# A change to a kernel

A Trainium2 kernel in Tile. Each change is traced through the code before it is run; then its result is given, and at the end why.

## The inputs

The reference program's inputs, by name, type and shape:

~~~text
L0_attn_x: float32 [8, 256, 128]
L0_attn_Wq: float32 [1024, 128]
L0_attn_Wk: float32 [1024, 128]
L0_attn_Wv: float32 [2048, 128]
L0_attn_Wb: float32 [16, 128]
L0_attn_Wa: float32 [16, 128]
L0_attn_A_log: float32 [16]
L0_attn_dt_bias: float32 [16]
L0_attn_Wo: float32 [128, 2048]
L0_attn_conv_q: float32 [1024, 4]
L0_attn_conv_k: float32 [1024, 4]
L0_attn_conv_v: float32 [2048, 4]
L0_ffn_weight: float32 [128, 128]
L1_attn_wq: float32 [128, 128]
L1_attn_wk: float32 [32, 128]
L1_attn_wv: float32 [32, 128]
L1_attn_wo: float32 [128, 128]
L1_ffn_Wr: float32 [8, 128]
L1_ffn_Wg: float32 [8, 512, 128]
L1_ffn_Wu: float32 [8, 512, 128]
L1_ffn_Wd: float32 [8, 128, 512]
~~~

## The kernel

This version passes the check below. Parts that the changes do not touch are left out, as marked.

~~~python
from contextlib import ExitStack
import numpy as np
import concourse.bass as bass
import concourse.tile as tile
from concourse import mybir
from concourse._compat import with_exitstack
F32 = mybir.dt.float32
I32 = mybir.dt.int32
AF = mybir.ActivationFunctionType
ALU = mybir.AluOpType
AX = mybir.AxisListType
PSUM = bass.MemoryType.PSUM
DRAM = bass.MemoryType.DRAM
P = 128
B, T, D = 8, 256, 128
NT = B * T // P
H, DK, DV, KW = 16, 64, 128, 4
C = 64
NC = T // C
NPR = H // 2
HP = NPR // 2
NH = NPR // HP
S32 = 32
NKV, GS, HD = 4, 4, 8
E, DFF = 8, 512
NF = DFF // P
TS = T // P
LISTS = (12, 4)
NEG = -1e30
C_ID, C_LE, C_GT, C_ONE, C_CAUSAL = 0, 1, 2, 3, 4
C_LE64 = C_CAUSAL + 2
N_CONST = C_LE64 + 1
def constants():
# ... lines 34 to 47 left out
    eye = np.tile(np.eye(S32, dtype=np.float32).reshape(1, S32, S32), (P, 1, 1))
    return c, eye
L_LT, L_ONE, L_IOTA = 0, P, 2 * P
L_ID = L_IOTA + P
L_TRI = L_ID + NT
L_CUT = L_TRI + 2 * E * E
N_LISTS = L_CUT + NT
def lists():
    c = np.zeros((P, N_LISTS), np.float32)
    r = np.arange(P)
    c[:, L_LT : L_LT + P] = r[:, None] < r[None, :]
    c[:, L_ONE : L_ONE + P] = 1.0
    c[:, L_IOTA : L_IOTA + P] = r[None, :]
    c[:, L_ID : L_ID + NT] = P * np.arange(NT)[None, :] + r[:, None]
    e = np.arange(E)
    c[:, L_TRI : L_TRI + 2 * E * E] = np.stack([e[None, :] < e[:, None], e[None, :] <= e[:, None]]).reshape(-1)
    c[:, L_CUT : L_CUT + NT] = P * np.arange(NT)
    return c
def in_turns(*parts):
    parts = list(parts)
    while parts:
        for part in list(parts):
            try:
                next(part)
            except StopIteration:
                parts.remove(part)
        yield
@with_exitstack
def block_kernel(ctx: ExitStack, tc: tile.TileContext, a, out):
    nc = tc.nc
    mm = nc.tensor.matmul
    cp = ctx.enter_context(tc.tile_pool(name="const", bufs=1))
    x_in = a["x"].rearrange("(n p) d -> p n d", p=P)
    x_out = out.rearrange("(n p) d -> p n d", p=P)
    dram = ctx.enter_context(tc.tile_pool(name="dram", bufs=1, space=DRAM))
    x1 = dram.tile([P, NT, D], F32, name="x1")
    xTd = dram.tile([P, NT * P], F32, name="xTd")
    cst = cp.tile([P, N_CONST, P], F32, name="cst")
    nc.scalar.dma_start(cst, a["cst"])
    wab = cp.tile([P, 2, 2 * NPR], F32, name="wab")
    nc.scalar.dma_start(wab, a["wab"].rearrange("d p g i -> d p (g i)"))
    gate = cp.tile([P, 2, NPR], F32, name="gate")
# ... lines 90 to 92 left out
    conv = cp.tile([P, 32, KW], F32, name="conv")
    nc.sync.dma_start(conv, a["conv"])
    def const(i):
        return cst[:, i, :]
# ... lines 97 to 100 left out
    epsln = cp.tile([P, 1], F32, name="epsln")
    nc.gpsimd.memset(epsln, 1e-5)
    def over_heads(m):
        return m.unsqueeze(1).to_broadcast([P, 4, P])
    def over_cols(v, n=P):
        return v.unsqueeze(2).to_broadcast([P, v.shape[1], n])
    def layernorm(x, xn, sp, tag):
        n = x.shape[1]
        st = sp.tile([P, n, 6], F32, tag="ln_st", name=f"st{tag}")
        mv = sp.tile([P, n, 2], F32, tag="ln_mv", name=f"mv{tag}")
        rstd = sp.tile([P, n], F32, tag="ln_rstd", name=f"rstd{tag}")
        for j in range(n):
            nc.vector.bn_stats(st[:, j, :], x[:, j, :])
            nc.vector.bn_aggr(mv[:, j, :], st[:, j, :])
        nc.scalar.activation(rstd, mv[:, :, 1], AF.Sqrt, bias=epsln)
        nc.vector.reciprocal(rstd, rstd)
        for j in range(n):
            nc.vector.tensor_scalar(xn[:, j, :], x[:, j, :], mv[:, j, 0:1], rstd[:, j : j + 1], ALU.subtract, ALU.mult)
    gx = ExitStack()
    wp = gx.enter_context(tc.tile_pool(name="g_w", bufs=1))
    NBC = B * NC
    shape = [P, NBC, NPR]
    la = wp.tile(shape, F32, name="la")
    beta = wp.tile(shape, F32, name="beta")
    pin = wp.tile(shape, F32, name="pin")
    dec = wp.tile(shape, F32, name="dec")
    pend = wp.tile(shape, F32, name="pend")
    wo = wp.tile([P, H, D], F32, name="wo")
    with tc.tile_pool(name="g_ln", bufs=2) as lp, tc.tile_pool(name="g_lp", bufs=4, space=PSUM) as pp:
        x = lp.tile([P, NT, D], F32, name="x", bufs=1)
        xT = lp.tile([P, NT * P], F32, name="xT", bufs=1)
# ... lines 132 to 134 left out
        for q in range(4):
            cols = slice(512 * q, 512 * (q + 1))
            xn = lp.tile([P, 4, D], F32, tag="ln_xn", name=f"xna{q}")
            layernorm(x[:, 4 * q : 4 * q + 4, :], xn, lp, f"a{q}")
            ps = pp.tile([P, 4, P], F32, tag="ps", name=f"lnpsa{q}")
# ... lines 140 to 143 left out
        ps = pp.tile([P, NBC, 2 * NPR], F32, tag="ps", name="gateps")
# ... lines 145 to 148 left out
        z = lp.tile(shape, F32, tag="rla", name="gate_z")
        e = lp.tile(shape, F32, tag="dm", name="gate_e")
        u = lp.tile(shape, F32, tag="rla", name="gate_u")
        r = lp.tile(shape, F32, tag="dm", name="gate_r")
        negA = wp.tile([P, NPR], F32, name="negA")
        def over_chunks(v):
            return v.unsqueeze(1).to_broadcast(shape)
# ... lines 156 to 172 left out
        for lhsT, dst, name in ((le, pin, "pin"), (gt, dec, "dec"), (ones, pend, "pend")):
            ps = pp.tile(shape, F32, tag="ps", name=f"{name}ps")
            mm(ps, lhsT, la, start=True, stop=True)
            nc.scalar.activation(dst, ps, AF.Exp)
    with (
        gx,
        tc.tile_pool(name="g_s", bufs=2) as sp,
        tc.tile_pool(name="g_b", bufs=2) as bp,
        tc.tile_pool(name="g_g", bufs=2) as gp,
        tc.tile_pool(name="g_d", bufs=2, space=DRAM) as dp,
        tc.tile_pool(name="g_pa", bufs=2, space=PSUM) as pa,
        tc.tile_pool(name="g_pb", bufs=2, space=PSUM) as pb,
        tc.tile_pool(name="g_pc", bufs=1, space=PSUM) as pc,
        tc.tile_pool(name="g_pp", bufs=3, space=PSUM) as pp,
    ):
        mts = [wp.tile([P, NH, NC, HP, C], F32, name=f"mt{i}") for i in range(2)]
        for m in mts:
            nc.gpsimd.memset(m, 0.0)
        def projected(xT, step, i0, i1, dst, tag):
            w = sp.tile([P, 2, P], F32, tag="w", name=f"w{tag}", bufs=6)
            nc.sync.dma_start(w, a["wqkv"][step])
            ps = pa.tile([P, 2, T], F32, tag="pa", name=f"proj{tag}")
            y = sp.tile([P, 2, T], F32, tag="y", name=f"y{tag}")
            for j, i in enumerate((i0, i1)):
                mm(ps[:, j, :], w[:, j, :], xT, start=True, stop=True)
            for j, i in enumerate((i0, i1)):
                nc.scalar.activation(y[:, j, :], ps[:, j, :], AF.Copy, scale=conv[:, i, KW - 1 : KW])
                for s in range(1, KW):
# ... lines 201 to 207 left out
                    )
            if len(dst.shape) == 4:
                y = y.rearrange("p h (c t) -> p h c t", t=C)
            nc.scalar.activation(dst, y, AF.Silu)
        def rsqrt(dst, src, tag):
            t = bp.tile(list(src.shape), F32, tag="rsq", name=f"rsq{tag}")
            bits = dst.bitcast(I32)
            nc.vector.tensor_scalar(bits, src.bitcast(I32), 1, None, ALU.logical_shift_right)
            nc.vector.tensor_scalar(bits, bits, -1.0, float(0x5F3759DF), ALU.mult, ALU.add)
            for _ in range(3):
                nc.vector.tensor_tensor(t, dst, dst, ALU.mult)
                nc.vector.scalar_tensor_tensor(t, t, -0.5, src, ALU.mult, ALU.mult)
                nc.vector.scalar_tensor_tensor(dst, t, 1.5, dst, ALU.add, ALU.mult)
        def rows(h):
            return slice(C * h, C * h + C)
        def quad(h, k):
            return slice(C * h + S32 * k, C * h + S32 * k + S32)
        def channels(b, kq):
            xT = bp.tile([P, T], F32, tag="xT", name=f"xT{b}")
            nc.sync.dma_start(xT, xTd[:, b * T : (b + 1) * T])
            nrm = bp.tile([P, 2, NC, NPR], F32, tag="nrm", name=f"nrm{b}")
            for n in range(NH):
                ps = pb.tile([P, 2 * T], F32, tag="ps", name=f"nr{b}_{n}")
                for i in range(HP):
                    dst = kq[n][:, i]
                    projected(xT, HP * n + i, NPR + HP * n + i, HP * n + i, dst, f"{b}_{n}_{i}")
                    sq = sp.tile([P, 2 * T], F32, tag="sq", name=f"sq{b}_{n}_{i}")
                    nc.scalar.activation(sq, dst.rearrange("p s t -> p (s t)"), AF.Square)
                    mm(ps[S32 * i : S32 * i + S32, :], heads, sq, start=True, stop=True)
                nr = sp.tile([P, 2, T], F32, tag="nr", name=f"nr{b}_{n}", bufs=1)
                nc.scalar.copy(nr.rearrange("p s t -> p (s t)"), ps)
                nps = pb.tile([P, 2, NC, HP], F32, tag="ps", name=f"nps{b}_{n}")
                for s in range(2):
                    for c in range(NC):
                        for h in range(2):
                            mm(
                                nps[rows(h), s, c, :],
                                nr[:, s, c * C : (c + 1) * C],
                                pick[:, h, :],
                                start=True,
                                stop=True,
                            )
                hs = slice(n * HP, (n + 1) * HP)
                nc.vector.tensor_scalar(nrm[:, :, :, hs], nps, 1e-12, None, ALU.max)
            return xT, nrm
        def values(b, xT, vt, rn):
            for i in range(NPR):
                vT = sp.tile([P, NC, 2, C], F32, tag="vT", name=f"vT{b}_{i}")
                dst = vT.rearrange("p c h t -> p h c t")
                projected(xT, NPR + i, 2 * NPR + 2 * i, 2 * NPR + 2 * i + 1, dst, f"v{b}_{i}")
                ps = pa.tile([P, NC, DV], F32, tag="pa", name=f"vps{b}_{i}")
                for c in range(NC):
                    nc.tensor.transpose(ps[:, c, :], vT[:, c].rearrange("p h t -> p (h t)"), ident)
                nc.vector.tensor_tensor(vt[i // HP][:, :, i % HP, :], ps, over_cols(rn[:, :, i], DV), ALU.mult)
        def chunks(b, kq, nrm, mt):
            bc = slice(b * NC, (b + 1) * NC)
            small = [P, NC, NPR]
            r2 = bp.tile(small, F32, tag="r2", name=f"r2{b}")
            rn = bp.tile(small, F32, tag="rn", name=f"rn{b}")
            rsqrt(rn, nrm[:, 0], f"k{b}")
            nc.vector.tensor_tensor(r2, rn, rn, ALU.mult)
            nbr = bp.tile(small, F32, tag="nbr", name=f"nbr{b}")
            nc.vector.scalar_tensor_tensor(nbr, beta[:, bc], -1.0, r2, ALU.mult, ALU.mult)
            nbp = bp.tile(small, F32, tag="nbp", name=f"nbp{b}")
            nc.vector.tensor_tensor(nbp, nbr, pin[:, bc], ALU.mult)
            nbh = bp.tile([P, NH, NC, HP], F32, tag="nbh", name=f"nbh{b}")
            nc.gpsimd.tensor_copy(nbh.rearrange("p n c i -> p c n i"), nbr.rearrange("p c (n i) -> p c n i", i=HP))
            nlt = bp.tile([P, NH, NC, HP, C], F32, tag="nlt", name=f"nlt{b}")
            at = {}
            for c in range(NC):
                tag = f"{b}_{c}"
                cols = slice(c * C, (c + 1) * C)
                rla = gp.tile([P, NPR, C], F32, tag="rla", name=f"rla{tag}", bufs=1)
                nc.gpsimd.tensor_tensor(
                    rla,
                    le64.unsqueeze(1).to_broadcast([P, NPR, C]),
                    over_cols(la[:, b * NC + c, :], C),
                    ALU.mult,
                )
                ps = pb.tile([P, NPR, C], F32, tag="ps", name=f"G{tag}")
                mm(ps, gt, rla, start=True, stop=True)
                dm = gp.tile([P, NPR, C], F32, tag="dm", name=f"dm{tag}")
                nc.scalar.activation(dm, ps, AF.Exp)
                dz = gp.tile([P, NPR, C], F32, tag="dz", name=f"dz{tag}", bufs=1)
                nc.gpsimd.tensor_tensor(dz, dm, le64.unsqueeze(1).to_broadcast([P, NPR, C]), ALU.mult)
                for n in range(NH):
                    ps = pb.tile([P, HP, 2, C], F32, tag="ps", name=f"kk{tag}_{n}")
                    for i in range(HP):
                        for h in range(2):
                            mm(
                                ps[rows(h), i],
                                kq[n][rows(h), i, 0, cols],
                                kq[n][rows(h), i, :, cols],
                                start=True,
                                stop=True,
                            )
                    hs = slice(n * HP, (n + 1) * HP)
                    nc.vector.tensor_tensor(nlt[:, n, c], ps[:, :, 0, :], dm[:, hs], ALU.mult)
                    at[c, n] = bp.tile([P, HP, C], F32, tag="at", name=f"at{tag}_{n}", bufs=16)
                    nc.vector.tensor_tensor(at[c, n], ps[:, :, 1, :], dz[:, hs], ALU.mult)
                if c > 0:
                    ps = pb.tile([P, NPR, C], F32, tag="ps", name=f"pb{tag}")
                    mm(ps, ones, rla, start=True, stop=True)
                    pbs = gp.tile([P, NPR, C], F32, tag="pb", name=f"pb{tag}", bufs=1)
                    nc.scalar.activation(pbs, ps, AF.Exp)
# ... lines 313 to 316 left out
            ps = pc.tile([NC * NPR, P], F32, tag="ps", name=f"nbT{b}")
            nc.tensor.transpose(ps, nbh.rearrange("p n c i -> p (n c i)"), ident)
            nbT = gp.tile([NC * NPR, P], F32, tag="nbT", name=f"nbT{b}", bufs=1)
            nc.vector.tensor_copy(nbT, ps)
            nbd = gp.tile([P, S32], F32, tag="nbd", name=f"nbd{b}", bufs=1)
            raw = dp.tile([4, NC * NPR, S32, S32], F32, tag="raw", name=f"raw{b}")
# ... lines 323 to 329 left out
            nb = gp.tile([P, S32, S32], F32, tag="nb", name=f"nb{b}", bufs=1)
            nc.sync.dma_start(nb, raw.rearrange("k b j t -> (k b) j t"))
            nc.gpsimd.tensor_tensor(nb, nb, nbd.unsqueeze(1).to_broadcast([P, S32, S32]), ALU.mult)
            md = gp.tile([P, S32, S32], F32, tag="md", name=f"md{b}", bufs=1)
            nc.sync.dma_start(md, a["eye"])
            tmp = gp.tile([P, S32 * S32 // 4], F32, tag="tmp", name=f"tmp{b}", bufs=1)
            for s in range(S32 - 1):
                n, m = s + 1, S32 - 1 - s
                to = tmp[:, : n * m].rearrange("p (j t) -> p j t", t=m)
                nc.gpsimd.tensor_tensor(
                    to,
                    md[:, :n, s : s + 1].to_broadcast([P, n, m]),
                    nb[:, s : s + 1, s + 1 :].to_broadcast([P, n, m]),
                    ALU.mult,
                )
                nc.gpsimd.tensor_tensor(md[:, :n, s + 1 :], md[:, :n, s + 1 :], to, ALU.add)
            inv = dp.tile([4, NC * NPR, S32, S32], F32, tag="inv", name=f"inv{b}")
            nc.sync.dma_start(inv.rearrange("k b j t -> (k b) j t"), md)
# ... lines 348 to 353 left out
            m00 = gp.tile([P, NH, NC, HP, S32], F32, tag="nb", name=f"m00{b}", bufs=1)
# ... lines 355 to 357 left out
            for n in range(NH):
                ps = pc.tile([P, NC, HP, S32], F32, tag="ps", name=f"X{b}_{n}")
                for c in range(NC):
                    for i in range(HP):
                        for h in range(2):
                            mm(
                                ps[quad(h, 1), c, i],
                                nlt[quad(h, 0), n, c, i, S32:],
                                m00[quad(h, 0), n, c, i],
                                start=True,
                                stop=True,
                            )
                xs = gp.tile([P, NC, HP, S32], F32, tag="xs", name=f"xs{b}_{n}")
                for h in range(2):
                    q1 = quad(h, 1)
                    nc.vector.tensor_tensor(
                        xs[q1], ps[q1], nbh[q1, n].unsqueeze(3).to_broadcast([S32, NC, HP, S32]), ALU.mult
                    )
                ps = pc.tile([P, NC, HP, S32], F32, tag="ps", name=f"M{b}_{n}")
                for c in range(NC):
                    for i in range(HP):
                        for h in range(2):
                            mm(
                                ps[quad(h, 0), c, i],
                                xs[quad(h, 1), c, i],
                                mt[quad(h, 1), n, c, i, S32:],
                                start=True,
                                stop=True,
                            )
                for h in range(2):
                    q0 = quad(h, 0)
                    nc.scalar.copy(mt[q0, n, :, :, S32:], ps[q0])
            return at, rn, nbp
        def recurrence(b, kq, vt, nrm, mt, at, nbp):
            S = [None] * NH
            ss = bp.tile([P, NC, NPR], F32, tag="ss", name=f"ss{b}")
            for c in range(NC):
                for n in range(NH):
                    tag = f"{b}_{c}_{n}"
                    hs = slice(n * HP, (n + 1) * HP)
                    cols = slice(c * C, (c + 1) * C)
                    def pair_mm(ps, lhsT, rhs, more=None):
                        for i in range(HP):
                            for h in range(2):
                                mm(ps[rows(h), i], lhsT(i, rows(h)), rhs(i, rows(h)), start=True, stop=more is None)
                            if more is not None:
                                for h in range(2):
                                    mm(ps[rows(h), i], more[0](i, rows(h)), more[1](i, rows(h)), start=False, stop=True)
                    ps = pp.tile([P, HP, C], F32, tag="ps", name=f"kt{tag}")
                    pair_mm(
                        ps, lambda i, r: kq[n][r, i, 0, cols], lambda i, r: ident[r, r]
                    )
                    if c > 0:
                        kb = gp.tile([P, HP, C], F32, tag="kb", name=f"kb{tag}")
                        nc.vector.tensor_tensor(kb, ps, over_cols(nbp[:, c, hs], C), ALU.mult)
                    if c + 1 < NC:
                        kd = gp.tile([P, HP, C], F32, tag="kd", name=f"kd{tag}")
                        nc.vector.tensor_tensor(kd, ps, over_cols(dec[:, b * NC + c, hs], C), ALU.mult)
                    state = None
                    if c > 0:
                        ps = pp.tile([P, HP, C], F32, tag="ps", name=f"Y{tag}")
                        pair_mm(ps, lambda i, r: kb[r, i], lambda i, r: mt[r, n, c, i])
                        yn = gp.tile([P, HP, C], F32, tag="yn", name=f"yn{tag}")
# ... lines 421 to 423 left out
                    ps = pp.tile([P, HP, DV], F32, tag="ps", name=f"W{tag}")
                    pair_mm(ps, lambda i, r: mt[r, n, c, i], lambda i, r: vt[n][r, c, i], state)
                    ws = gp.tile([P, HP, DV], F32, tag="ws", name=f"ws{tag}", bufs=3)
                    nc.scalar.copy(ws, ps)
                    if c + 1 < NC:
                        s_out = gp.tile([P, HP, DV], F32, tag=f"S{n}", name=f"S{tag}")
                        ps = pp.tile([P, HP, DV], F32, tag="ps", name=f"Sp{tag}")
# ... lines 431 to 433 left out
                        else:
                            for i in range(HP):
                                h = n * HP + i
                                nc.vector.scalar_tensor_tensor(
# ... lines 438 to 441 left out
                                    ALU.mult,
                                    ALU.add,
                                )
                        S[n] = s_out
                    if c > 0:
                        state = (lambda i, r: kq[n][r, i, 1, cols], lambda i, r: s_in[r, i])
                    ps = pp.tile([P, HP, DV], F32, tag="ps", name=f"O{tag}")
                    pair_mm(ps, lambda i, r: at[c, n][r, i], lambda i, r: ws[r, i], state)
                    nc.scalar.copy(vt[n][:, c], ps)
                    sq = gp.tile([P, HP, DV], F32, tag="osq", name=f"osq{tag}", bufs=1)
                    nc.scalar.activation(sq, ps, AF.Square)
                    nc.vector.tensor_reduce(ss[:, c, hs], sq, AX.X, ALU.add)
            eps = bp.tile([P, NC, NPR], F32, tag="eps", name=f"eps{b}")
            nc.vector.tensor_scalar(eps, nrm[:, 1], 1e-6, None, ALU.mult)
            nc.vector.scalar_tensor_tensor(ss, ss, 1.0 / DV, eps, ALU.mult, ALU.add)
            rs = bp.tile([P, NC, NPR], F32, tag="rs", name=f"rs{b}")
            rsqrt(rs, ss, f"o{b}")
            xr = bp.tile([P, 2, D], F32, tag="xr", name=f"xr{b}")
            nc.sync.dma_start(xr, x_in[:, 2 * b : 2 * b + 2, :])
            for t in range(2):
                oT = {}
                yps = pp.tile([P, D], F32, tag="ps", name=f"yps{b}_{t}")
                for n in range(NH):
                    for par in range(2):
# ... lines 466 to 471 left out
                        ps = pp.tile([P, HP, P], F32, tag="ps", name=f"oTps{b}_{c}_{n}")
                        for i in range(HP):
                            nc.tensor.transpose(ps[:, i, :], o[:, i, :], ident)
                        oT[par, n] = gp.tile([P, HP, P], F32, tag="oT", name=f"oT{b}_{c}_{n}", bufs=3)
                        nc.vector.tensor_copy(oT[par, n], ps)
                    for h in range(2 * HP):
                        for par in range(2):
                            mm(
                                yps[rows(par), :],
                                oT[par, n][:, h // 2, rows(h % 2)],
                                wo[:, 2 * HP * n + h, :],
                                start=(n == 0 and h == 0),
                                stop=(n == NH - 1 and h == 2 * HP - 1),
                            )
                nc.vector.tensor_tensor(xr[:, t, :], yps, xr[:, t, :], ALU.add)
            nc.sync.dma_start(x1[:, 2 * b : 2 * b + 2, :], xr)
        before = None
        for b in range(B + 1):
            if b < B:
                kq = [bp.tile([P, HP, 2, T], F32, tag="kq", name=f"kq{b}_{n}", bufs=4) for n in range(NH)]
                xT, nrm = channels(b, kq)
                mt = mts[b % 2]
                parts = chunks(b, kq, nrm, mt)
            if before:
                recurrence(*before)
            if b < B:
                vt = [bp.tile([P, NC, HP, DV], F32, tag="vt", name=f"vt{b}_{n}", bufs=4) for n in range(NH)]
                values(b, xT, vt, parts[1])
                before = (b, kq, vt, nrm, mt, parts[0], parts[2])
    with (
        tc.tile_pool(name="t_w", bufs=1) as wp,
        tc.tile_pool(name="t_s", bufs=2) as sp,
        tc.tile_pool(name="t_pp", bufs=4, space=PSUM) as pp,
        tc.tile_pool(name="t_p2", bufs=2, space=PSUM) as p2,
    ):
        xb = [wp.tile([P, TS, D], F32, name=f"x{b}") for b in range(B)]
        for b in range(B):
            nc.sync.dma_start(xb[b], x1[:, TS * b : TS * b + TS, :])
        wf = wp.tile([P, D], F32, name="wf")
        nc.sync.dma_start(wf, a["wf"])
        wq = wp.tile([P, GS, P], F32, name="wq")
        nc.sync.dma_start(wq, a["wq1"])
        wk = wp.tile([P, P], F32, name="wk")
        nc.sync.dma_start(wk, a["wk1"])
        wv = wp.tile([P, NKV * HD], F32, name="wv")
        nc.sync.dma_start(wv, a["wv1"])
        wo1 = wp.tile([P, GS, D], F32, name="wo1")
        nc.sync.dma_start(wo1, a["wo1"])
        sel = wp.tile([P, NKV], F32, name="sel")
        nc.sync.dma_start(sel, a["sel"])
        wr = wp.tile([P, E], F32, name="wr")
        nc.sync.dma_start(wr, a["wr"])
        rank = wp.tile([P, E], F32, name="rank")
        nc.sync.dma_start(rank, a["rank"])
        lc = wp.tile([P, N_LISTS], F32, name="lc")
        nc.sync.dma_start(lc, a["lists"])
        wg = wp.tile([P, E * DFF], F32, name="wg")
        wu = wp.tile([P, E * DFF], F32, name="wu")
        wd = wp.tile([P, E * DFF], F32, name="wd")
# ... lines 531 to 535 left out
        sgn = wp.tile([P, D], F32, name="sgn")
        neg = wp.tile([P, D], F32, name="neg")
        nc.vector.tensor_scalar(sgn, wf, 0.0, None, ALU.is_gt)
        nc.vector.tensor_scalar(neg, wf, 0.0, None, ALU.is_lt)
        nc.vector.tensor_tensor(sgn, sgn, neg, ALU.subtract)
        causal = cst[:, C_CAUSAL : C_CAUSAL + 2, :].rearrange("p c t -> p (c t)")
        def normed(x, tag):
            xn = sp.tile([P, TS, D], F32, tag="xn", name=f"xn{tag}", bufs=3)
            layernorm(x, xn, sp, tag)
            ps = pp.tile([P, TS, P], F32, tag="ps", name=f"lnps{tag}")
            for j in range(TS):
                nc.tensor.transpose(ps[:, j, :], xn[:, j, :], ident)
            xT = sp.tile([P, T], F32, tag="xT", name=f"xT{tag}", bufs=3)
            nc.scalar.copy(xT, ps.rearrange("p n t -> p (n t)"))
            return xn, xT
        def scores(b, j, m0, nk, qT, kT):
            hb = GS // nk
            pss = [p2.tile([P, 2, hb, nk * P], F32, tag="p2", name=f"sc{b}_{j}_{m0}_{i}") for i in range(NKV // 2)]
            for m in range(hb):
                for g in range(NKV):
                    rows = slice(32 * g, 32 * g + HD)
                    mm(
                        pss[g // 2][:, g % 2, m],
                        qT[rows, m0 + m, j * P : (j + 1) * P],
                        kT[rows, : nk * P],
                        start=True,
                        stop=True,
                    )
            return pss
        def softmax(b, j, m0, nk, pss, va, cx):
            hb = GS // nk
            mask = causal[:, (2 - nk) * P :]
            low = sp.tile([P, NKV, hb], F32, tag="low", name=f"low{b}_{j}_{m0}")
            aT = []
            for g in range(NKV):
                tag = f"{b}_{j}_{m0}_{g}"
                sc = sp.tile([P, hb, nk * P], F32, tag="scs", name=f"scs{tag}", bufs=6)
                for m in range(hb):
                    lo = low[:, g, m : m + 1]
                    nc.vector.tensor_tensor_reduce(
                        sc[:, m], pss[g // 2][:, g % 2, m], mask, -(HD**-0.5), -NEG, ALU.add, ALU.min, lo
                    )
                    nc.scalar.activation(sc[:, m], sc[:, m], AF.Exp, bias=lo, scale=-1.0)
                tp = pp.tile([P, nk, hb, P], F32, tag="ps", name=f"tp{tag}")
# ... lines 580 to 582 left out
                aT.append(sp.tile([P, nk, hb, P], F32, tag="aT", name=f"aT{tag}", bufs=8))
# ... lines 584 to 587 left out
            av = pp.tile([P, hb, P], F32, tag="ps", name=f"av{b}_{j}_{m0}")
# ... lines 589 to 598 left out
        def finish(b, j, cx, x):
            dn = pp.tile([P, GS, NKV], F32, tag="ps", name=f"dn{b}_{j}")
            for m in range(GS):
                mm(dn[:, m, :], cx[:, m, :], sel, start=True, stop=True)
            rn = sp.tile([P, GS, NKV], F32, tag="rn", name=f"rn{b}_{j}")
            nc.vector.reciprocal(rn, dn)
            rd = sp.tile([P, GS, NKV, 32], F32, tag="rd", name=f"rd{b}_{j}")
            nc.gpsimd.tensor_copy(rd, rn.unsqueeze(3).to_broadcast([P, GS, NKV, 32]))
            db = pp.tile([P, GS, P], F32, tag="ps", name=f"db{b}_{j}")
            for m in range(GS):
                mm(db[:, m, :], rd[:, m].rearrange("p g r -> p (g r)"), ident, start=True, stop=True)
            nc.vector.tensor_tensor(cx, db, cx, ALU.mult)
            ps = pp.tile([P, D], F32, tag="ps", name=f"ao{b}_{j}")
            for m in range(GS):
                mm(ps, cx[:, m, :], wo1[:, m, :], start=(m == 0), stop=(m == GS - 1))
            nc.vector.tensor_tensor(x[:, j, :], ps, x[:, j, :], ALU.add)
        def attention(b):
            x = xb[b]
            _, xT = normed(x, f"f{b}")
            ps = pp.tile([P, TS, D], F32, tag="ps", name=f"sl{b}")
            for j in range(TS):
                mm(ps[:, j, :], xT[:, j * P : (j + 1) * P], sgn, start=True, stop=True)
            nc.vector.tensor_tensor(x, ps, x, ALU.add)
            yield
            _, xT = normed(x, f"t{b}")
            qT = sp.tile([P, GS, T], F32, tag="qT", name=f"qT{b}")
            kT = sp.tile([P, T], F32, tag="kT", name=f"kT{b}")
            for i in range(GS // 2):
                ps = pp.tile([P, 2, T], F32, tag="ps", name=f"q1_{b}_{i}")
                for m in range(2):
                    mm(ps[:, m, :], wq[:, 2 * i + m, :], xT, start=True, stop=True)
                nc.scalar.copy(qT[:, 2 * i : 2 * i + 2, :], ps)
            ps = pp.tile([P, T], F32, tag="ps", name=f"k1_{b}")
            mm(ps, wk, xT, start=True, stop=True)
            nc.vector.tensor_copy(kT, ps)
            va = sp.tile([P, TS, NKV, 32], F32, tag="va", name=f"va{b}")
            nc.gpsimd.memset(va, 0.0)
            nc.gpsimd.memset(va[:, :, :, HD : HD + 1], 1.0)
            ps = pp.tile([P, TS, NKV, HD], F32, tag="ps", name=f"v1_{b}")
            for j in range(TS):
                mm(ps[:, j], xT[:, j * P : (j + 1) * P], wv, start=True, stop=True)
            nc.vector.tensor_copy(va[:, :, :, 0:HD], ps)
            parts = [(j, m0, j + 1) for j in range(TS) for m0 in range(0, GS, GS // (j + 1))]
            pss = scores(b, *parts[0], qT, kT)
            yield
            for i, (j, m0, nk) in enumerate(parts):
                ahead = scores(b, *parts[i + 1], qT, kT) if i + 1 < len(parts) else None
                if m0 == 0:
                    cx = sp.tile([P, GS, P], F32, tag="cx", name=f"cx{b}_{j}", bufs=4)
                softmax(b, j, m0, nk, pss, va, cx)
                if m0 + GS // nk == GS:
                    finish(b, j, cx, x)
                pss = ahead
                yield
        class Tokens:
            def __init__(self, t0, n):
                self.t0, self.n, self.s = t0, n, t0
                self.kt = (2 * n * P + E * (P - 1)) // P
                self.xn = dram.tile([n * P, D], F32, name=f"xn{t0}")
                self.ys = dram.tile([self.kt * P, D], F32, name=f"ys{t0}")
                self.lg = wp.tile([P, n, E], F32, name=f"lg{t0}")
        def route(b, seg):
            xn, xT = normed(xb[b], f"e{b}")
            n = slice(TS * b - seg.t0, TS * b - seg.t0 + TS)
            nc.sync.dma_start(seg.xn.rearrange("(n p) d -> p n d", p=P)[:, n, :], xn)
            ps = pp.tile([P, TS, E], F32, tag="ps", name=f"lg{b}")
            for j in range(TS):
                mm(ps[:, j], xT[:, j * P : (j + 1) * P], wr, start=True, stop=True)
            nc.vector.tensor_copy(seg.lg[:, n, :], ps)
        def choose(seg):
            s, n = seg.s, seg.n
            def small(name):
                return wp.tile([P, n, E], F32, name=f"{name}{s}")
            def one(name):
                return wp.tile([P, n], F32, name=f"{name}{s}")
            lg, sc, rest, cand = seg.lg, small("r_sc"), small("r_rest"), small("r_cand")
            mx, den, top = one("r_mx"), one("r_den"), one("r_top")
            nc.vector.tensor_reduce(mx, lg, AX.X, ALU.max)
            nc.vector.tensor_tensor(sc, lg, over_cols(mx, E), ALU.subtract)
            nc.scalar.activation(sc, sc, AF.Exp)
            nc.vector.tensor_reduce(den, sc, AX.X, ALU.add)
            nc.vector.reciprocal(den, den)
            nc.vector.tensor_tensor(sc, sc, over_cols(den, E), ALU.mult)
            ranks = rank.unsqueeze(1).to_broadcast([P, n, E])
            score = [one("r_s0"), one("r_s1")]
            hit = seg.hit = wp.tile([P, 2, n, E], F32, name=f"hit{s}")
            seg.w = wp.tile([P, 2, n], F32, name=f"cw{s}")
            def first_max(src, best, dst):
                nc.vector.tensor_reduce(best, src, AX.X, ALU.max)
                nc.vector.tensor_tensor(cand, src, over_cols(best, E), ALU.is_equal)
                nc.vector.tensor_tensor(cand, cand, ranks, ALU.mult)
                nc.vector.tensor_reduce(top, cand, AX.X, ALU.max)
                nc.vector.tensor_tensor(dst, cand, over_cols(top, E), ALU.is_equal)
            first_max(sc, score[0], hit[:, 0])
            nc.vector.scalar_tensor_tensor(rest, hit[:, 0], -2.0, sc, ALU.mult, ALU.add)
            first_max(rest, score[1], hit[:, 1])
            nc.vector.tensor_tensor(den, score[0], score[1], ALU.add)
            nc.vector.tensor_scalar(den, den, float(np.finfo(np.float32).eps), None, ALU.add)
            nc.vector.reciprocal(den, den)
            for i in range(2):
                nc.vector.tensor_tensor(seg.w[:, i], score[i], den, ALU.mult)
        def make_lists(seg):
            s, n, kt, hit = seg.s, seg.n, seg.kt, seg.hit
            def tmp(name, shape, dtype=F32):
                return wp.tile([P] + shape, dtype, name=f"l_{name}{s}")
            both = tmp("both", [n, E])
            nc.vector.tensor_tensor(both, hit[:, 0], hit[:, 1], ALU.add)
            upto = tmp("upto", [n, E])
            nc.vector.tensor_copy(upto[:, 0], both[:, 0])
            for i in range(1, n):
                nc.vector.tensor_tensor(upto[:, i, :], upto[:, i - 1, :], both[:, i, :], ALU.add)
            lt, one, iota = (lc[:, i : i + P] for i in (L_LT, L_ONE, L_IOTA))
            ps = pp.tile([P, n + 1, E], F32, tag="ps", name=f"place{s}")
            mm(ps[:, n, :], one, upto[:, n - 1, :], start=True, stop=True)
            mm(ps[:, 0, :], lt, both[:, 0, :], start=True, stop=True)
            mm(ps[:, 1:n, :], one, upto[:, : n - 1, :], start=True, stop=False)
            mm(ps[:, 1:n, :], lt, both[:, 1:, :], start=False, stop=True)
            cut = tmp("cut", [E, n])
            nc.vector.tensor_tensor(
                cut,
                ps[:, n, :].unsqueeze(2).to_broadcast([P, E, n]),
                lc[:, L_CUT : L_CUT + n].unsqueeze(1).to_broadcast([P, E, n]),
                ALU.is_gt,
            )
            tiles = tmp("tiles", [E])
            nc.vector.tensor_reduce(tiles, cut, AX.X, ALU.add)
            tri = tmp("tri", [2, E, E])
            nc.vector.tensor_tensor(
                tri,
                lc[:, L_TRI : L_TRI + 2 * E * E].rearrange("p (a e f) -> p a e f", a=2, e=E),
                tiles.unsqueeze(1).unsqueeze(1).to_broadcast([P, 2, E, E]),
                ALU.mult,
            )
            first = tmp("first", [2, E])
            nc.vector.tensor_reduce(first, tri, AX.X, ALU.add)
            nc.vector.tensor_scalar(first[:, 0, :], first[:, 0, :], float(P), None, ALU.mult)
            place = tmp("place", [n, E])
            nc.vector.tensor_tensor(place, ps[:, :n, :], first[:, 0, :].unsqueeze(1).to_broadcast([P, n, E]), ALU.add)
            at2 = tmp("at2", [2, n, E])
            nc.vector.tensor_tensor(at2, hit, place.unsqueeze(1).to_broadcast([P, 2, n, E]), ALU.mult)
            pl = tmp("pl", [2 * n])
            nc.vector.tensor_reduce(pl, at2.rearrange("p c n e -> p (c n) e"), AX.X, ALU.add)
            seg.at = tmp("at", [2 * n], I32)
            nc.vector.tensor_copy(seg.at, pl)
            ti = tmp("ti", [2 * n], I32)
            nc.vector.tensor_scalar(ti, seg.at, 7, None, ALU.logical_shift_right)
            tf = tmp("tf", [2 * n])
            nc.vector.tensor_copy(tf, ti)
            row = tmp("row", [2 * n])
            nc.vector.scalar_tensor_tensor(row, tf, -float(P), pl, ALU.mult, ALU.add)
            inrow = tmp("inrow", [2 * n, P])
            nc.vector.tensor_tensor(inrow, over_cols(row), iota.unsqueeze(1).to_broadcast([P, 2 * n, P]), ALU.is_equal)
            intile = tmp("intile", [2, n, kt])
            flat = intile.rearrange("p c n k -> p (c n) k")
            nc.vector.tensor_tensor(
                flat, over_cols(tf, kt), iota[:, :kt].unsqueeze(1).to_broadcast([P, 2 * n, kt]), ALU.is_equal
            )
            ids = lc[:, L_ID : L_ID + n].unsqueeze(1).unsqueeze(3).to_broadcast([P, 2, n, kt])
            nc.vector.tensor_tensor(intile, intile, ids, ALU.mult)
            ps = pp.tile([P, kt], F32, tag="ps", name=f"token{s}")
            for c in range(2 * n):
                mm(ps, inrow[:, c, :], flat[:, c, :], start=(c == 0), stop=(c == 2 * n - 1))
            seg.tok = tmp("tok", [kt], I32)
            nc.vector.tensor_copy(seg.tok, ps)
            past = tmp("past", [kt, E])
            nc.vector.tensor_tensor(
                past,
                first[:, 1, :].unsqueeze(1).to_broadcast([P, kt, E]),
                iota[:, :kt].unsqueeze(2).to_broadcast([P, kt, E]),
                ALU.is_le,
            )
            ex = tmp("ex", [kt])
            nc.vector.tensor_reduce(ex, past, AX.X, ALU.add)
            nc.vector.tensor_scalar(ex, ex, float(E - 1), None, ALU.min)
            seg.ex = tmp("exi", [kt], I32)
            nc.vector.tensor_copy(seg.ex, ex)
        def experts(seg):
            s = seg.s
            def rows(k):
                tag = f"{s}_{k}"
                xs = sp.tile([P, D], F32, tag="xs", name=f"xs{tag}", bufs=8)
                nc.gpsimd.indirect_dma_start(
                    out=xs,
                    out_offset=None,
                    in_=seg.xn,
                    in_offset=bass.IndirectOffsetOnAxis(ap=seg.tok[:, k : k + 1], axis=0),
                )
                ps = pp.tile([P, P], F32, tag="ps", name=f"xsT{tag}")
                nc.tensor.transpose(ps, xs, ident)
                xsT = sp.tile([P, P], F32, tag="xsT", name=f"xsT{tag}", bufs=3)
                nc.scalar.copy(xsT, ps)
                ev = nc.values_load(
                    seg.ex[0:1, k : k + 1],
                    engines=[mybir.EngineType.PE],
                    min_val=0,
                    max_val=E - 1,
                    skip_runtime_bounds_check_because="at most E - 1 by the minimum that was taken",
                )
                return k, ev, xsT
            def hidden(k, ev, xsT):
                tag = f"{s}_{k}"
                ps = p2.tile([P, 2, DFF], F32, tag="p2", name=f"gu{tag}")
                for i, w in enumerate((wg, wu)):
                    mm(ps[:, i], xsT, w[:, bass.ds(ev * DFF, DFF)], start=True, stop=True)
                h = sp.tile([P, NF, P], F32, tag="h", name=f"h{tag}", bufs=3)
                hf = h.rearrange("p f t -> p (f t)")
                nc.scalar.activation(hf, ps[:, 0], AF.Relu)
                nc.vector.tensor_tensor(hf, ps[:, 1], hf, ALU.mult)
                return k, ev, h
            def output(k, ev, h):
                tag = f"{s}_{k}"
                ps = pp.tile([P, NF, P], F32, tag="ps", name=f"hTp{tag}")
                for f in range(NF):
                    nc.tensor.transpose(ps[:, f, :], h[:, f, :], ident)
                hT = sp.tile([P, NF, P], F32, tag="hT", name=f"hT{tag}", bufs=3)
                nc.scalar.copy(hT, ps)
                ps = pp.tile([P, D], F32, tag="ps", name=f"o{tag}")
                for f in range(NF):
                    mm(ps, hT[:, f, :], wd[:, bass.ds(ev * DFF + f * D, D)], start=(f == 0), stop=(f == NF - 1))
                y = sp.tile([P, D], F32, tag="y", name=f"y{tag}", bufs=4)
                nc.vector.tensor_copy(y, ps)
                nc.sync.dma_start(seg.ys[k * P : (k + 1) * P, :], y)
            stage = {}
            for i in range(seg.kt + 2):
                if i < seg.kt:
                    stage[i] = rows(i)
                if 0 <= i - 1 < seg.kt:
                    stage[i - 1] = hidden(*stage[i - 1])
                if 0 <= i - 2:
                    output(*stage.pop(i - 2))
                yield
        def combine(seg):
            for i in range(seg.n):
                b, j = divmod(seg.t0 + i, TS)
                for c in range(2):
                    y = sp.tile([P, D], F32, tag="yg", name=f"yg{b}_{j}_{c}", bufs=8)
                    nc.gpsimd.indirect_dma_start(
                        out=y,
                        out_offset=None,
                        in_=seg.ys,
                        in_offset=bass.IndirectOffsetOnAxis(ap=seg.at[:, c * seg.n + i : c * seg.n + i + 1], axis=0),
                    )
                    xt = xb[b][:, j, :]
                    nc.vector.scalar_tensor_tensor(xt, y, seg.w[:, c, i : i + 1], xt, ALU.mult, ALU.add)
                nc.sync.dma_start(x_out[:, seg.t0 + i, :], xb[b][:, j, :])
                yield
        def attended(bs, seg):
            for i in range(0, len(bs), 2):
                yield from in_turns(*(attention(b) for b in bs[i : i + 2]))
                for b in bs[i : i + 2]:
                    route(b, seg)
                yield
        work, late, t0 = iter(()), [], 0
        for n in LISTS:
            seg = Tokens(t0, n)
            for _ in attended(range(t0 // TS, (t0 + n) // TS), seg):
                for _ in range(2):
                    next(work, None)
            choose(seg)
            make_lists(seg)
            for _ in work:
                pass
            work = in_turns(experts(seg), *late)
            late = [combine(seg)]
            t0 += n
        for part in (work, *late):
            for _ in part:
                pass
def kernel(**inputs):
    import concourse.bacc as bacc
    from concourse.bass_utils import run_bass_kernel_spmd
    i = {k: np.asarray(v) for k, v in inputs.items()}
    def t(m):
        return np.swapaxes(m, -1, -2)
    wq1 = np.zeros((D, GS, NKV, 32), np.float32)
    wq1[..., :HD] = t(i["L1_attn_wq"]).reshape(D, NKV, GS, HD).transpose(0, 2, 1, 3)
    wk1 = np.zeros((D, NKV, 32), np.float32)
    wk1[..., :HD] = t(i["L1_attn_wk"]).reshape(D, NKV, HD)
    wo1 = np.zeros((NKV, 32, GS, D), np.float32)
    wo1[:, :HD] = t(i["L1_attn_wo"]).reshape(NKV, GS, HD, D).transpose(0, 2, 1, 3)
    sel = np.zeros((NKV, 32, NKV), np.float32)
    for g in range(NKV):
        sel[g, HD, g] = 1.0
    cst, eye = constants()
    arrays = {
        "x": i["L0_attn_x"].reshape(B * T, D),
        "cst": cst,
        "eye": eye,
        "wab": np.stack([t(i["L0_attn_Wa"]), t(i["L0_attn_Wb"])]).reshape(2, D, NPR, 2).transpose(1, 3, 0, 2),
        "A_log": i["L0_attn_A_log"].reshape(NPR, 2).T,
        "dt_bias": i["L0_attn_dt_bias"].reshape(NPR, 2).T,
        "conv": np.concatenate([i["L0_attn_conv_q"], i["L0_attn_conv_k"], i["L0_attn_conv_v"]])
        .reshape(32, P, KW)
        .transpose(1, 0, 2),
        "wqkv": np.concatenate(
            [
                np.stack([t(i["L0_attn_Wk"]).reshape(D, NPR, P), t(i["L0_attn_Wq"]).reshape(D, NPR, P)], axis=2),
                t(i["L0_attn_Wv"]).reshape(D, NPR, 2, DV),
            ],
            axis=1,
        ).transpose(1, 0, 2, 3),
        "wo": t(i["L0_attn_Wo"]).reshape(H, DV, D).transpose(1, 0, 2),
        "wf": t(i["L0_ffn_weight"]),
        "wq1": wq1.reshape(D, GS, P),
        "wk1": wk1.reshape(D, P),
        "wv1": t(i["L1_attn_wv"]),
        "wo1": wo1.reshape(P, GS, D),
        "sel": sel.reshape(P, NKV),
        "lists": lists(),
        "wr": t(i["L1_ffn_Wr"]),
        "rank": np.tile(np.arange(E, 0, -1, dtype=np.float32), (P, 1)),
        "wg": t(i["L1_ffn_Wg"]).transpose(1, 0, 2).reshape(D, E * DFF),
        "wu": t(i["L1_ffn_Wu"]).transpose(1, 0, 2).reshape(D, E * DFF),
        "wd": t(i["L1_ffn_Wd"]).reshape(E, NF, P, D).transpose(2, 0, 1, 3).reshape(P, E * DFF),
    }
    arrays = {f"in_{k}": np.ascontiguousarray(v) for k, v in arrays.items()}
    nc = bacc.Bacc("TRN2", target_bir_lowering=False, num_devices=1)
    aps = {
        k[3:]: nc.dram_tensor(k, v.shape, mybir.dt.from_np(v.dtype), kind="ExternalInput").ap()
        for k, v in arrays.items()
    }
    out = nc.dram_tensor("out_x", (B * T, D), F32, kind="ExternalOutput").ap()
    with tile.TileContext(nc) as tc:
        block_kernel(tc, aps, out)
    r = run_bass_kernel_spmd(nc, [arrays], core_ids=[0])
    return r.results[0]["out_x"].reshape(B, T, D)
~~~

## The check

Each version is built for the chip and then run in the instruction-level simulator with its race detector on. The run must end, and the outputs must be finite and agree with the reference within bounds. A version can fail by a data race, a semaphore race, a deadlock, NaN or inf, wrong values, a read of memory that it has not written, or a refusal by the build. The simulator fills memory that was never written with NaN and refuses most reads of bytes that still belong to an earlier tile. Tile gives a tile its slot at its first write; tiles of one tag take their slots in the order in which the code first writes them, while other ready work may be reordered; a deadlock over slots is found when the kernel is built.

## Change 1, to the kernel above

~~~diff
--- before.py
+++ after.py
@@ -689,14 +689,17 @@
                 nc.vector.tensor_tensor(cand, cand, ranks, ALU.mult)
                 nc.vector.tensor_reduce(top, cand, AX.X, ALU.max)
                 nc.vector.tensor_tensor(dst, cand, over_cols(top, E), ALU.is_equal)
+            yield
             first_max(sc, score[0], hit[:, 0])
             nc.vector.scalar_tensor_tensor(rest, hit[:, 0], -2.0, sc, ALU.mult, ALU.add)
             first_max(rest, score[1], hit[:, 1])
+            yield
             nc.vector.tensor_tensor(den, score[0], score[1], ALU.add)
             nc.vector.tensor_scalar(den, den, float(np.finfo(np.float32).eps), None, ALU.add)
             nc.vector.reciprocal(den, den)
             for i in range(2):
                 nc.vector.tensor_tensor(seg.w[:, i], score[i], den, ALU.mult)
+            yield
         def make_lists(seg):
             s, n, kt, hit = seg.s, seg.n, seg.kt, seg.hit
             def tmp(name, shape, dtype=F32):
@@ -713,6 +716,7 @@
             mm(ps[:, 0, :], lt, both[:, 0, :], start=True, stop=True)
             mm(ps[:, 1:n, :], one, upto[:, : n - 1, :], start=True, stop=False)
             mm(ps[:, 1:n, :], lt, both[:, 1:, :], start=False, stop=True)
+            yield
             cut = tmp("cut", [E, n])
             nc.vector.tensor_tensor(
                 cut,
@@ -736,7 +740,7 @@
             nc.vector.tensor_tensor(place, ps[:, :n, :], first[:, 0, :].unsqueeze(1).to_broadcast([P, n, E]), ALU.add)
             at2 = tmp("at2", [2, n, E])
             nc.vector.tensor_tensor(at2, hit, place.unsqueeze(1).to_broadcast([P, 2, n, E]), ALU.mult)
-            pl = tmp("pl", [2 * n])
+            pl = seg.pl = tmp("pl", [2 * n])
             nc.vector.tensor_reduce(pl, at2.rearrange("p c n e -> p (c n) e"), AX.X, ALU.add)
             seg.at = tmp("at", [2 * n], I32)
             nc.vector.tensor_copy(seg.at, pl)
@@ -746,6 +750,7 @@
             nc.vector.tensor_copy(tf, ti)
             row = tmp("row", [2 * n])
             nc.vector.scalar_tensor_tensor(row, tf, -float(P), pl, ALU.mult, ALU.add)
+            yield
             inrow = tmp("inrow", [2 * n, P])
             nc.vector.tensor_tensor(inrow, over_cols(row), iota.unsqueeze(1).to_broadcast([P, 2 * n, P]), ALU.is_equal)
             intile = tmp("intile", [2, n, kt])
@@ -759,7 +764,9 @@
             for c in range(2 * n):
                 mm(ps, inrow[:, c, :], flat[:, c, :], start=(c == 0), stop=(c == 2 * n - 1))
             seg.tok = tmp("tok", [kt], I32)
-            nc.vector.tensor_copy(seg.tok, ps)
+            seg.tokf = tmp("tokf", [kt])
+            nc.vector.tensor_copy(seg.tokf, ps)
+            nc.vector.tensor_copy(seg.tok, seg.tokf)
             past = tmp("past", [kt, E])
             nc.vector.tensor_tensor(
                 past,
@@ -772,6 +779,7 @@
             nc.vector.tensor_scalar(ex, ex, float(E - 1), None, ALU.min)
             seg.ex = tmp("exi", [kt], I32)
             nc.vector.tensor_copy(seg.ex, ex)
+            yield
         def experts(seg):
             s = seg.s
             def rows(k):
@@ -827,7 +835,14 @@
                 if 0 <= i - 2:
                     output(*stage.pop(i - 2))
                 yield
-        def combine(seg):
+        def combine(seg, after=None):
+            at = seg.at
+            if after is not None:
+                at = wp.tile([P, 2 * seg.n], I32, name=f"at_late{seg.s}")
+                nc.vector.scalar_tensor_tensor(
+                    seg.pl, after.tokf[:, 0:1].to_broadcast([P, 2 * seg.n]), 0.0, seg.pl, ALU.mult, ALU.add
+                )
+                nc.vector.tensor_copy(at, seg.pl)
             for i in range(seg.n):
                 b, j = divmod(seg.t0 + i, TS)
                 for c in range(2):
@@ -836,34 +851,43 @@
                         out=y,
                         out_offset=None,
                         in_=seg.ys,
-                        in_offset=bass.IndirectOffsetOnAxis(ap=seg.at[:, c * seg.n + i : c * seg.n + i + 1], axis=0),
+                        in_offset=bass.IndirectOffsetOnAxis(ap=at[:, c * seg.n + i : c * seg.n + i + 1], axis=0),
                     )
                     xt = xb[b][:, j, :]
                     nc.vector.scalar_tensor_tensor(xt, y, seg.w[:, c, i : i + 1], xt, ALU.mult, ALU.add)
                 nc.sync.dma_start(x_out[:, seg.t0 + i, :], xb[b][:, j, :])
                 yield
-        def attended(bs, seg):
-            for i in range(0, len(bs), 2):
-                yield from in_turns(*(attention(b) for b in bs[i : i + 2]))
-                for b in bs[i : i + 2]:
-                    route(b, seg)
-                yield
-        work, late, t0 = iter(()), [], 0
+        segs, t0 = [], 0
         for n in LISTS:
-            seg = Tokens(t0, n)
-            for _ in attended(range(t0 // TS, (t0 + n) // TS), seg):
-                for _ in range(2):
-                    next(work, None)
-            choose(seg)
-            make_lists(seg)
-            for _ in work:
-                pass
-            work = in_turns(experts(seg), *late)
-            late = [combine(seg)]
+            segs.append(Tokens(t0, n))
             t0 += n
-        for part in (work, *late):
-            for _ in part:
-                pass
+        def listed(i):
+            seg = segs[i]
+            yield from choose(seg)
+            yield from make_lists(seg)
+            parts = [experts(seg)]
+            if i:
+                parts.append(combine(segs[i - 1], segs[i]))
+            yield from in_turns(*parts)
+            if i + 1 == len(segs):
+                yield from combine(seg)
+        todo, active, hold = list(range(B)), [], 0
+        lists_left = list(range(len(segs)))
+        while todo or active:
+            if todo and hold <= 0 and sum(b is not None for b, _ in active) < 2:
+                active.append((todo[0], attention(todo.pop(0))))
+                hold = 3
+            hold -= 1
+            for b, part in list(active):
+                if next(part, part) is not part:
+                    continue
+                active.remove((b, part))
+                if b is None:
+                    continue
+                seg = segs[lists_left[0]]
+                route(b, seg)
+                if TS * (b + 1) == seg.t0 + seg.n:
+                    active.append((None, listed(lists_left.pop(0))))
 def kernel(**inputs):
     import concourse.bacc as bacc
     from concourse.bass_utils import run_bass_kernel_spmd
~~~

### Trace

**Step 1. The hunks, in order.**
- `choose` gains three `yield`s and becomes a generator. It touches the `wp` tiles `r_*`, `hit` and `cw`.
- `make_lists` gains `yield`s after the `place` matmuls (PSUM tag "ps" of `pp`), after `row`, and at the end.
- `pl` is kept as `seg.pl`. A new f32 tile `tokf` of width `kt` takes the PSUM result, and `tok` is now cast from it.
- `combine(seg, after=None)` may build `at_late` (I32, 2n wide) from `after.tokf[:, 0:1] * 0.0 + seg.pl`, and gathers from `seg.ys` through it.
- The driver changes. `attended`, `work`, `late` and the drain `for _ in work: pass` go. In come `segs`, `listed(i)`, and a loop over `todo`/`active` with `hold`.

**Step 2. New operands.** Does `tokf` have a writer before it is read? `nc.vector.tensor_copy(seg.tokf, ps)` follows the matmul loop over 2n columns, which covers all `kt` columns with start on c == 0 and stop on the last. `tok` then reads `tokf` in SBUF. In `combine`, in0 is a [P,1] slice broadcast to [P,2n], the scalar is 0.0, and in1 is `seg.pl` of width 2n. All are f32 in SBUF on VectorE. Token ids are finite, so the product is 0 and `pl` keeps its value. `at_late` is written in full by `tensor_copy(at, seg.pl)`. The `wp` growth is two `tokf` rows (31 and 15 floats) and one row of 24 ints, so no space sum is needed.

**Step 3. Lifetimes across the new yields.** Can the `place` tile lose its slot while suspended? It is a `pp` tile read by `cut` and `place` after the yield. Tile releases it after all its accessors, so a later "ps" tile waits for those reads. Those readers need only the place matmuls, `hit` and constants, and no later "ps" tile. No slot cycle comes from it.

**Step 4. Length of `attention`.** There is one yield after the `sgn` add and one after the first `scores`. Then `parts` is j=0, nk=1: m0=0; j=1, nk=2: m0=0 and 2. That is three parts and three yields, five in all, so the sixth `next` ends it.

**Step 5. The driver by hand.** A start sets `hold = 3` and each round subtracts one. b=0 starts in round 0, leaving hold at 2, then 1, then 0, and b=1 starts in round 3. b=0 ends in round 5. In round 6 only b=1 is active and hold is 0, so b=2 starts. Hence b starts in round 3b and ends in round 3b+5, in order.
- b=5 ends in round 20. `TS * (b + 1)` = 12 = 0 + 12, so `listed(0)` is appended and first advanced in round 21. `lists_left` is [1].
- b=6 ends in round 23 and is routed to `segs[1]`, with index TS*6 - 12 = 0.
- b=7 starts in round 21 and ends in round 26. 16 = 12 + 4, so `listed(1)` starts in round 27.

Each row goes to the right segment, and `seg.lg` is full before its `choose`. Routing order closes.

**Step 6. `listed(0)` by rounds.** `choose` takes three yields, rounds 21 to 23, and `make_lists` three, rounds 24 to 26. `kt` = (2·12·128 + 8·127)//128 = 4088//128 = 31. `experts(segs[0])` starts in round 27 with i=0. `rows(i)` runs in round 27+i, and `output(k)` in round 29+k:
- `output(0)` in round 29;
- `output(4)` in round 33;
- `output(15)` in round 44;
- `output(30)` in round 59.

**Step 7. `listed(1)` by rounds.** `choose` takes rounds 27 to 29 and `make_lists` 30 to 32. In round 33 `in_turns(experts(segs[1]), combine(segs[0], segs[1]))` begins. The body of `combine` first runs there, so `segs[1].tokf` and `segs[0].pl` exist. It handles one i per round, rounds 33 to 44.

**Step 8. Has `segs[0].ys` been written by round 33?** The only writer is `nc.sync.dma_start(seg.ys[k * P : (k + 1) * P, :], y)` in `output`. `listed(0)` stands ahead of `listed(1)` in `active`, so in round 33 outputs 0 to 4 have been issued in code order. That is rows 0 to 639 of 31·128 = 3968. The first gather of `combine` comes next, with `in_=seg.ys`. Its indices are places such as `first[:, 0] * P` plus the rank within the expert.

1536 tokens with two choices each give 3072 entries, so at most 640 can lie in the five written tiles. Tokens whose choice falls on later experts have places above 639. Even the last trip, i=11 in round 44, sees outputs 0 to 15 only, rows 0 to 2047, fewer than the 3072 entries need.

**Step 9. Does anything else order the gathers after the later outputs?** Tile draws dependencies from the order in which accesses are written. A gather written before `output(5)` gets no edge from it. Instead the later write to `ys` must wait for the earlier read. The `tokf` multiply ties `at_late` to segment 1's token list, which depends on `segs[1].lg` and not on `experts(segs[0])`. In the earlier driver, `for _ in work: pass` exhausted `experts(segs[0])` before `in_turns(experts(seg), *late)` began its combine. That block is gone, and `listed(1)` waits for nothing of `listed(0)`. The read before the write is therefore fixed in the program, whatever the schedule.

**Step 10. Is it rather a race or a hang?** Accesses to `ys` are ordered, only in the wrong direction, so no unordered pair follows. Later outputs wait for gathers; gathers wait for segment 1's lists, issued before round 33, and for `yg` slots freed by the adds into `xb`. None needs a later `output`.

Two interleaved `experts` share `xsT` and `h` with 3 buffers each. At `rows(i)` of one, live are its i-1 and the other's i-1 plus the new tile, three in all. The same count holds for `h`. No cycle shows in the printed lines. The bodies of `scores` and `finish` hold their own tiles as before, and part of `softmax` is left out.

**Step 11. What the gather brings.** `ys` is a DRAM tile whose rows 640 and up are unwritten at that point. The simulator holds NaN there. The `scalar_tensor_tensor` would carry it into `xb[b]` and then `x_out`. The origin is the read of never-written rows. NaN further on is the same fault seen later.

**Step 12. Weighing.** The new tiles, yields and routing close. The ordering of `combine(segs[0])` against `experts(segs[0])` does not: 26 of 31 tiles are missing at the first gather, on every schedule. The forecast is a read of memory not yet written, with NaN in the output as the next likeliest label.

Verdict before the run: it reads memory that it has not written, or goes out of bounds (chance of passing: 4 in 100).

### Result

The version produced NaN or inf.

~~~text
NonfiniteError: ys0_12182 has 11136 nan elements, 67.96875% of the runs that the gather moves
~~~

## Trying a fix

Steps 8 and 9 found this fault: `ys0` is `segs[0].ys`, and 11136 NaN elements are 87 rows of 128, or 67.96875% of a 128-row gather. A repair must write every `output` of the earlier segment before its `combine`; `listed` can wait there.

~~~diff
--- before.py
+++ after.py
@@ -862,4 +862,5 @@
             segs.append(Tokens(t0, n))
             t0 += n
+        done = []
         def listed(i):
             seg = segs[i]
@@ -869,5 +870,8 @@
             if i:
                 parts.append(combine(segs[i - 1], segs[i]))
+            while len(done) < i:
+                yield
             yield from in_turns(*parts)
+            done.append(i)
             if i + 1 == len(segs):
                 yield from combine(seg)
~~~

`listed(0)` appends to `done` in round 61, after `output(30)` in round 59, and `listed(1)` then starts its experts and `combine(segs[0], segs[1])`. All 31 tiles of `ys0` precede the gathers in code order, so each gather waits for them. The list work stays spread over rounds. No tile is added, and the two `experts` no longer interleave. What remains is a fault hidden behind the first, for instance slots in left-out lines, which seems unlikely. Chance of passing: 90 in 100.

The patched version passed the check.

In the patched code the gathers from `ys0` follow all 31 stores, and the pass bears out that this was the fault; the patched version was not run on a chip. The patch cures the fault but adds more order than needed: `experts(segs[1])` also waits for `experts(segs[0])`, though only `combine` reads `ys0`. It gives up the change's overlap of the two experts and keeps the spread list work. A wait at the head of `combine`, before its first gather, would put the same stores first and leave the two experts interleaved.

## Why change 1 failed

Tile takes dependencies from the order in which the code writes the accesses, so a gather depends only on the stores written before it; a later store is ordered after the gather. Before the change, `for _ in work: pass` exhausted the earlier experts before their `combine` could start.

A chip would be harmed (not run): the program orders the read before its producer, so the gather takes whatever bytes the DRAM held.

The trace in hindsight. The forecast of a failure and its cause were right. The label was not the first one named: the verdict said a read of unwritten memory, while the check reported NaN, which step 12 had put second. Steps 6 to 9 decided it, and their counts hold when recounted: `kt` 31, `experts` from round 27, `combine` from round 33, `output(15)` in round 44, `output(30)` in round 59.

The first result settles step 10's doubt about a hang before the gather: the program was built and ran as far as a gather from `ys0`. Step 11's path into `xb` and `x_out` was not reached, because the check stopped at the gathered data. The patched version no longer interleaves the two experts, so its pass says nothing about step 10's count of `xsT` and `h` slots; that the failing version was built does.

To carry over. When a driver of Python generators is rewritten under Tile, count the trips and check that every store whose bytes a read may take is traced before that read, above all where a drain such as `for _ in work: pass` is removed. For a gather whose indices come from data, that is every store to the rows that the indices can name. Tying the gather's index to another segment's list does not order it after the producer.
